# A change to a kernel

A Trainium2 kernel in Tile for eight cores. Each change is traced through the code before it is run; then its result is given, and at the end why.

## The inputs

From the reference program:

~~~python
kernel_name = 'mk_perceiver_d1_seqx_r4_73dd31'
~~~

The reference program's inputs, by name, type and shape, before any split over the cores:

~~~text
x: bfloat16 [1, 128, 512]
ctx_2048: bfloat16 [1, 12544, 512]
mask_BxS2_ff1: bfloat16 [1, 12544]
L0_xattn_Wq: bfloat16 [512, 512]
L0_xattn_bq: bfloat16 [512]
L0_xattn_Wk: bfloat16 [512, 512]
L0_xattn_bk: bfloat16 [512]
L0_xattn_Wv: bfloat16 [512, 512]
L0_xattn_bv: bfloat16 [512]
L0_xattn_Wqf: bfloat16 [64, 32]
L0_xattn_Wkf: bfloat16 [64, 32]
L0_xattn_Wo: bfloat16 [512, 512]
L0_xattn_bo: bfloat16 [512]
L0_attn_w_qkv: bfloat16 [1536, 512]
L0_attn_w_swiglu: bfloat16 [4096, 512]
L0_attn_w_out: bfloat16 [512, 2048]
L0_ffn_w_router: bfloat16 [2, 512]
L0_ffn_w_fc: bfloat16 [2, 2048, 512]
L0_ffn_w_proj: bfloat16 [2, 512, 2048]
~~~

## The kernel

This version passes the check below. Lines that stand in the diff are not repeated here, as marked.

~~~python
# ... lines 1 to 3 stand in the diff
AF = mybir.ActivationFunctionType
OP = mybir.AluOpType
BF = mybir.dt.bfloat16
F32 = mybir.dt.float32
# ... lines 8 to 16 stand in the diff
    return {
        "x": (None, CORES, None),
        "ctx_2048": (None, CORES, None),
        "mask_BxS2_ff1": (None, CORES),
        "L0_xattn_Wq": (CORES, None),
        "L0_xattn_bq": (CORES,),
        "L0_xattn_bv": (CORES,),
        "L0_attn_w_out": (None, CORES),
        "L0_ffn_w_fc": (None, CORES, None),
        "L0_ffn_w_proj": (None, None, CORES),
    }
def kernel(tc, ins, outs):
    nc = tc.nc
    x_in = ins["x"][0]
    ctx = ins["ctx_2048"][0]
    mask = ins["mask_BxS2_ff1"]
    pid = nc.sync.partition_id()
    with (
        tc.sbuf_pool(name="sb", bufs=1) as sb,
# ... lines 36 to 41 stand in the diff
        idb = sb.tile([128, 128], BF, name="idb")
        make_identity(nc, idb[:])
        idf = sb.tile([128, 128], F32, name="idf")
        make_identity(nc, idf[:])
        ones = sb.tile([128, 128], BF, name="ones")
        nc.gpsimd.memset(ones[:], 1.0 / 512.0)
        tri = sb.tile([128, 128], BF, name="tri")
        make_upper_triangular(nc, tri[:], 1.0, True)
        kvs = sb.tile([128, 8, 66], BF, name="kvs")
        nc.gpsimd.memset(kvs[:], 0.0)
        def const_col(val, name):
            t = sb.tile([128, 1], F32, name=name)
            nc.gpsimd.memset(t[:], val)
            return t
# ... lines 56 to 64 stand in the diff
        def blocks_T(dst, X):
            nc.vector.transpose(
# ... lines 67 to 115 stand in the diff
        wout_n = sb.tile([128, 4, 256], BF, name="wout_n")
        nc.sync.dma_start(out=wout_n[:], in_=ins["L0_attn_w_out"][:, :].rearrange("(m p) h -> p m h", p=128))
# ... lines 118 to 308 stand in the diff
        oT = sb.tile([64, 128], BF, name="oT")
# ... lines 310 to 324 stand in the diff
        ss = sb.tile([128, 2], F32, name="ss")
        junk = sb.tile([128, 2, 64], F32, name="junk")
        for s in range(2):
# ... lines 328 to 366 stand in the diff
            for hc in range(2):
                for k in range(4):
# ... lines 369 to 414 stand in the diff
        for e in range(2):
            for hc in range(2):
# ... lines 417 to 436 stand in the diff
        for e in range(2):
            for hc in range(2):
                nc.tensor.matmul(pp[e][:], aT[:, e, hc], pjT[:, e, hc], start=(hc == 0), stop=(hc == 1))
        f0 = sb.tile([128, 512], F32, name="f0")
        nc.scalar.activation(f0[:], pp[0][:], AF.Copy, scale=gt[:, 0:1])
        fs = sb.tile([128, 512], BF, name="fs")
# ... lines 443 to 453 stand in the diff
        nc.scalar.copy(ob[:, 256:512], pout[:, 256:512])
        oa = sb.tile([128, 512], BF, name="oa")
        exchange(oa[:], ob[:], repeat="R t f -> S (R t) f")
        nc.sync.dma_start(out=outs[0][0], in_=oa[:])
~~~

## The check

Each version is built for the chip and then run in the instruction-level simulator with its race detector on. The run must end, and the outputs must be finite and agree with the reference within bounds. A version can fail by a data race, a semaphore race, a deadlock, NaN or inf, wrong values, a read of memory that it has not written, or a refusal by the build. The simulator fills memory that was never written with NaN and refuses most reads of bytes that still belong to an earlier tile. Tile gives a tile its slot at its first write; tiles of one tag take their slots in the order in which the code first writes them, while other ready work may be reordered; a deadlock over slots is found when the kernel is built.

## Change 1, to the kernel above

~~~diff
--- before.py
+++ after.py
@@ -1,3 +1,4 @@
+from contextlib import ExitStack
 import concourse.bass as bass
 from concourse import mybir
 from concourse.masks import make_identity, make_upper_triangular
@@ -8,9 +9,7 @@
 GROUPS = [list(range(8))]
 CORES = ("core_a", "core_b", "hbm")
 NTOK = 1568
-SB = 256
-NSB = 6
-REM = 32
+UNITS = (128, 256, 256, 32, 256, 256, 256, 128)
 EPS_LN = 1e-5
 EPS_RMS = 1.1920929e-07
 def input_shard_spec():
@@ -36,6 +35,7 @@
         tc.psum_pool(name="ps", bufs=1) as ps,
         nc.allow_non_contiguous_dma(reason="small vectors"),
         nc.allow_low_precision(reason="zeros and ones"),
+        ExitStack() as stack,
     ):
         def bank(tag, shape, dt=F32):
             return ps.tile(shape, dt, tag=tag, name=tag)
@@ -56,9 +56,11 @@
         eps_ln = const_col(EPS_LN, "eps_ln")
         eps_lr = const_col(EPS_RMS * EPS_LN, "eps_lr")
         eps_rm = const_col(EPS_RMS, "eps_rm")
-        def load_blocks(dst, src):
+        eps_y = const_col(1e-6, "eps_y")
+        def load_blocks(dst, src, engines=None):
             for i in range(4):
-                nc.sync.dma_start(
+                eng = nc.sync if engines is None else engines[i % len(engines)]
+                eng.dma_start(
                     out=dst[32 * i:32 * i + 32],
                     in_=src[:, 128 * i:128 * i + 128].rearrange("(j b) e -> b j e", b=32),
                 )
@@ -67,49 +69,79 @@
                 dst.rearrange("p c (j b) -> p j c b", b=32),
                 X.rearrange("p j (a c) -> p j c a", c=4),
             )
-        xg = []
-        def load_ctx(s):
-            X = sb.tile([128, SB // 32, 128], BF, name=f"xg{s}")
-            load_blocks(X, ctx[s * SB:(s + 1) * SB])
-            xg.append(X)
-        load_ctx(0)
+        def col4(ap, c):
+            return ap.rearrange("p (j c) -> p c j", c=4)[:, c]
+        starts = [sum(UNITS[:u]) for u in range(len(UNITS))]
+        xg = [sb.tile([128, n // 32, 128], BF, name=f"xg{u}") for u, n in enumerate(UNITS)]
+        ct = [sb.tile([128, 4, n], BF, name=f"ct{u}") for u, n in enumerate(UNITS)]
+        def load_ctx(u, engines=None):
+            load_blocks(xg[u], ctx[starts[u]:starts[u] + UNITS[u]], engines)
         wk_n = sb.tile([128, 4, 512], BF, name="wk_n")
-        for m in range(4):
-            nc.sync.dma_start(out=wk_n[:, m], in_=ins["L0_xattn_Wk"][128 * m:128 * m + 128])
+        def load_wk(eng, m):
+            eng.dma_start(out=wk_n[:, m], in_=ins["L0_xattn_Wk"][128 * m:128 * m + 128])
         wkf_n = sb.tile([64, 4, 32], BF, name="wkf_n")
-        nc.sync.dma_start(out=wkf_n[:, 0], in_=ins["L0_xattn_Wkf"][:, :])
         wqf_n = sb.tile([64, 2, 32], BF, name="wqf_n")
-        nc.sync.dma_start(out=wqf_n[:, 0], in_=ins["L0_xattn_Wqf"][:, :])
         rows = sb.tile([32, 128], BF, name="rows")
         nc.gpsimd.memset(rows[:], 0.0)
-        nc.sync.dma_start(out=rows[0:4, :], in_=ins["L0_xattn_bk"][:].rearrange("(m p) -> m p", p=128))
-        nc.sync.dma_start(out=rows[4:16, :], in_=mask[0, 0:1536].rearrange("(t p) -> t p", p=128))
-        nc.sync.dma_start(out=rows[16:17, 0:32], in_=mask[0:1, 1536:1568])
-        bo_c = sb.tile([128, 4], BF, name="bo_c")
-        nc.sync.dma_start(out=bo_c[:], in_=ins["L0_xattn_bo"][:].rearrange("(p c) -> p c", c=4))
-        wv_n = sb.tile([128, 4, 512], BF, name="wv_n")
-        for m in range(4):
-            nc.sync.dma_start(out=wv_n[:, m], in_=ins["L0_xattn_Wv"][128 * m:128 * m + 128])
-        load_ctx(1)
-        xrem = sb.tile([128, 1, 128], BF, name="xrem")
-        load_blocks(xrem, ctx[NSB * SB:NTOK])
+        nc.gpsimd.dma_start(out=wkf_n[:, 0], in_=ins["L0_xattn_Wkf"][:, :])
+        nc.gpsimd.dma_start(out=rows[0:4, :], in_=ins["L0_xattn_bk"][:].rearrange("(m p) -> m p", p=128))
+        tiles = []
+        for u, n in enumerate(UNITS):
+            for o in range(0, n, 128):
+                tiles.append((starts[u] + o, min(128, n)))
+        full_runs = []
+        for k, (t0, n) in enumerate(tiles):
+            if n == 128:
+                if full_runs and full_runs[-1][1] == k:
+                    full_runs[-1][1] = k + 1
+                else:
+                    full_runs.append([k, k + 1])
+            else:
+                krem = k
+                nc.gpsimd.dma_start(
+                    out=rows[4 + k:5 + k, :].rearrange("o (r a) -> o r a", r=4),
+                    in_=mask[0:1, t0:t0 + 32].rearrange("o (r a) -> o r a", r=1).to_broadcast([1, 4, 32]),
+                )
+        for k0, k1 in full_runs:
+            t0 = tiles[k0][0]
+            nc.gpsimd.dma_start(
+                out=rows[4 + k0:4 + k1, :],
+                in_=mask[0, t0:t0 + 128 * (k1 - k0)].rearrange("(t p) -> t p", p=128),
+            )
+        nc.gpsimd.dma_start(out=wqf_n[:, 0], in_=ins["L0_xattn_Wqf"][:, :])
         x_own = sb.tile([16, 512], BF, name="x_own")
-        nc.sync.dma_start(out=x_own[:], in_=x_in[:, :])
+        nc.gpsimd.dma_start(out=x_own[:], in_=x_in[:, :])
         bq_c = sb.tile([64, 1], BF, name="bq_c")
-        nc.sync.dma_start(out=bq_c[:], in_=ins["L0_xattn_bq"][:].rearrange("(p o) -> p o", o=1))
+        nc.gpsimd.dma_start(out=bq_c[:], in_=ins["L0_xattn_bq"][:].rearrange("(p o) -> p o", o=1))
         bv_b = sb.tile([128, 64], BF, name="bv_b")
-        nc.sync.dma_start(
+        nc.gpsimd.dma_start(
             out=bv_b[:], in_=ins["L0_xattn_bv"][:].rearrange("(o f) -> o f", o=1).to_broadcast([128, 64])
         )
+        bo_c = sb.tile([128, 4], BF, name="bo_c")
+        nc.gpsimd.dma_start(out=bo_c[:], in_=ins["L0_xattn_bo"][:].rearrange("(p c) -> p c", c=4))
+        rt_n = sb.tile([2, 512], BF, name="rt_n")
+        nc.gpsimd.dma_start(out=rt_n[:], in_=ins["L0_ffn_w_router"][:, :])
+        load_wk(nc.sync, 0)
+        load_ctx(0, (nc.scalar, nc.sync))
+        load_wk(nc.scalar, 1)
+        load_wk(nc.sync, 2)
+        load_wk(nc.scalar, 3)
+        wv_x = sb.tile([128, 16, 128], BF, name="wv_x")
+        load_blocks(wv_x, ins["L0_xattn_Wv"])
+        load_ctx(1)
+        load_ctx(2)
+        load_ctx(3)
         wq_x = sb.tile([128, 2, 128], BF, name="wq_x")
         load_blocks(wq_x, ins["L0_xattn_Wq"])
-        for s in range(2, NSB):
-            load_ctx(s)
+        load_ctx(4)
         wo_x = sb.tile([128, 16, 128], BF, name="wo_x")
         load_blocks(wo_x, ins["L0_xattn_Wo"])
+        load_ctx(5)
         qkv_x = sb.tile([128, 6, 128], BF, name="qkv_x")
         for t in range(3):
             load_blocks(qkv_x[:, 2 * t:2 * t + 2], ins["L0_attn_w_qkv"][bass.ds(pid * 64 + 512 * t, 64)])
+        load_ctx(6)
+        load_ctx(7)
         sw_x = sb.tile([128, 16, 128], BF, name="sw_x")
         for t in range(2):
             load_blocks(sw_x[:, 8 * t:8 * t + 8], ins["L0_attn_w_swiglu"][bass.ds(pid * 256 + 2048 * t, 256)])
@@ -118,191 +150,237 @@
         fc_x = sb.tile([128, 16, 128], BF, name="fc_x")
         for e in range(2):
             load_blocks(fc_x[:, 8 * e:8 * e + 8], ins["L0_ffn_w_fc"][e])
-        rt_n = sb.tile([2, 512], BF, name="rt_n")
-        nc.sync.dma_start(out=rt_n[:], in_=ins["L0_ffn_w_router"][:, :])
         pj_n = sb.tile([128, 2, 4, 256], BF, name="pj_n")
         for e in range(2):
             nc.sync.dma_start(
                 out=pj_n[:, e], in_=ins["L0_ffn_w_proj"][e].rearrange("(m p) h -> p m h", p=128)
             )
-        def pi_cols(ap, c):
-            return ap.rearrange("p (j c) -> p c j", c=4)[:, c]
-        wkT = sb.tile([128, 4, 512], BF, name="wkT")
-        wvT = sb.tile([128, 4, 512], BF, name="wvT")
-        ct = [sb.tile([128, 4, SB], BF, name=f"ct{s}") for s in range(NSB)]
-        ctr = sb.tile([128, 4, REM], BF, name="ctr")
-        blocks_T(ct[0], xg[0])
-        for m in range(2):
-            nc.vector.tensor_copy(wkf_n[:, 1 + m], wkf_n[:, 0])
-        nc.vector.tensor_copy(wkf_n[:, 3], wkf_n[:, 0])
-        nc.vector.tensor_copy(wqf_n[:, 1], wqf_n[:, 0])
-        tpi = 0
-        def proj_T(dst, nat, m, copy):
-            t = bank("tp", [128, 4, 128], BF)
-            for c in range(4):
-                nc.tensor.transpose(t[:, c], pi_cols(nat[:, m], c), idb[:])
-            copy(dst[:, :, 128 * m:128 * m + 128], t[:])
-        for m in range(4):
-            proj_T(wkT, wk_n, m, nc.scalar.copy if m % 2 == 0 else nc.vector.tensor_copy)
-        t = bank("tp", [128, 4, 128], BF)
-        nc.tensor.transpose(t[:, 0, 0:64], wkf_n[:].rearrange("p r d -> p (r d)"), idb[0:64, 0:64])
-        nc.tensor.transpose(t[0:64, 1, 0:64], wqf_n[:].rearrange("p r d -> p (r d)"), idb[0:64, 0:64])
-        nc.tensor.transpose(t[:, 2, 0:32], rows[:], idb[0:32, 0:32])
-        wkfT = sb.tile([128, 64], BF, name="wkfT")
-        nc.vector.tensor_copy(wkfT[:], t[:, 0, 0:64])
-        wqfT = sb.tile([64, 64], BF, name="wqfT")
-        nc.vector.tensor_copy(wqfT[:], t[0:64, 1, 0:64])
-        cols = sb.tile([128, 32], F32, name="cols")
-        nc.vector.tensor_copy(cols[:], t[:, 2, 0:32])
-        for m in range(4):
-            proj_T(wvT, wv_n, m, nc.scalar.copy if m % 2 == 0 else nc.vector.tensor_copy)
-        va = sb.tile([128, 13, 16, 33], BF, name="va")
-        for k in range(13):
-            n = 128 if k < 12 else REM
-            nc.gpsimd.tensor_copy(va[0:n, k, :, 32], cols[0:n, 4 + k:5 + k].to_broadcast([n, 16]))
-        def norm_T(xT, name, scale, eps, residual=False):
-            xx = sb.tile([128, 4, 2, 16], BF, name=name + "_xx")
-            nc.vector.tensor_copy(xx[:, :, 0], xT)
-            nc.scalar.activation(xx[:, :, 1], xT, AF.Square)
-            st = bank("tp", [128, 2, 16])
-            for c in range(4):
-                nc.tensor.matmul(st[:], ones[:], xx[:, c], start=(c == 0), stop=(c == 3))
-            mean = sb.tile([128, 16], F32, name=name + "_mean")
-            nc.vector.tensor_copy(mean[:], st[:, 0])
-            var = sb.tile([128, 16], F32, name=name + "_var")
-            nc.vector.tensor_tensor(var[:], mean[:], mean[:], OP.mult)
-            nc.vector.tensor_tensor(var[:], st[:, 1], var[:], OP.subtract)
-            var0 = sb.tile([128, 16], F32, name=name + "_var0")
-            nc.vector.tensor_scalar(var0[:], var[:], 0.0, None, OP.max)
-            xc = sb.tile([128, 4, 16], F32, name=name + "_xc")
-            nc.vector.tensor_tensor(xc[:], xT, mean[:].rearrange("p (o t) -> p o t", o=1).to_broadcast([128, 4, 16]), OP.subtract)
-            nc.scalar.activation(var[:], var0[:], AF.Ln, scale=scale, bias=eps[:])
-            nc.scalar.activation(var[:], var[:], AF.Exp, scale=-0.5)
-            xn = sb.tile([128, 4, 16], BF, name=name + "_xn")
-            nc.vector.tensor_tensor(xn[:], xc[:], var[:].rearrange("p (o t) -> p o t", o=1).to_broadcast([128, 4, 16]), OP.mult)
-            if not residual:
-                return xn
-            v2 = sb.tile([128, 16], F32, name=name + "_v2")
-            nc.scalar.activation(v2[:], var0[:], AF.Ln, bias=eps_ln[:])
-            nc.scalar.activation(v2[:], v2[:], AF.Exp, scale=-0.5)
-            xr = sb.tile([128, 4, 16], F32, name=name + "_xr")
-            nc.gpsimd.tensor_tensor(xr[:], xc[:], v2[:].rearrange("p (o t) -> p o t", o=1).to_broadcast([128, 4, 16]), OP.mult)
-            nc.gpsimd.tensor_tensor(xr[:], xr[:], xT, OP.add)
-            return xn, xr
         def exchange(dst, src, **pattern):
             with tc.collective(replica_groups=GROUPS, shared_outs=[dst], sems=1) as cc:
                 (recv,) = cc.sems
                 inc = cc.remote_dma_broadcast_einops(dst, src, remote_sem=recv, **pattern)
                 cc.wait_inc(recv, inc, acquire=[dst])
-        kt = [sb.tile([128, 4, SB], BF, name=f"kt{s}") for s in range(2)]
+        def bc4(ap):
+            return ap.rearrange("p (o t) -> p o t", o=1).to_broadcast([128, 4, 16])
+        stack.enter_context(tc.manual_schedule(engines={
+            mybir.EngineType.PE, mybir.EngineType.Activation, mybir.EngineType.DVE}))
+        nc.scalar.preload_act_table_set("natural_log_exp_and_others")
+        wkT = sb.tile([128, 4, 512], BF, name="wkT")
+        wvT = sb.tile([128, 4, 512], BF, name="wvT")
+        wkfT = sb.tile([128, 64], BF, name="wkfT")
+        wqfT = sb.tile([64, 64], BF, name="wqfT")
+        cols = sb.tile([128, 32], F32, name="cols")
+        def proj_T(dst, nat, m, tag, copy):
+            t = bank(tag, [128, 4, 128], BF)
+            for c in range(4):
+                nc.tensor.transpose(t[:, c], col4(nat[:, m], c), idb[:])
+            copy(dst[:, :, 128 * m:128 * m + 128], t[:])
+        for m in range(3):
+            nc.vector.tensor_copy(wkf_n[:, 1 + m], wkf_n[:, 0])
+        proj_T(wkT, wk_n, 0, "kp0", nc.scalar.copy)
+        blocks_T(ct[0], xg[0])
+        t = bank("tp", [128, 4, 128], BF)
+        nc.tensor.transpose(t[:, 0, 0:64], wkf_n[:].rearrange("p r d -> p (r d)"), idb[0:64, 0:64])
+        nc.tensor.transpose(t[:, 2, 0:32], rows[:], idb[0:32, 0:32])
+        nc.vector.tensor_copy(cols[:], t[:, 2, 0:32])
+        proj_T(wkT, wk_n, 1, "kp1", nc.scalar.copy)
+        proj_T(wkT, wk_n, 2, "kp2", nc.vector.tensor_copy)
+        nc.vector.tensor_copy(wkfT[:], t[:, 0, 0:64])
+        proj_T(wkT, wk_n, 3, "kp3", nc.scalar.copy)
+        va = sb.tile([128, len(tiles), 16, 33], BF, name="va")
+        nc.gpsimd.memset(va[:, krem, :, 32], 0.0)
+        for k, (t0, n) in enumerate(tiles):
+            nc.gpsimd.tensor_copy(va[0:n, k, :, 32], cols[0:n, 4 + k:5 + k].to_broadcast([n, 16]))
+        kt = [sb.tile([128, 4, 256], BF, name=f"kt{s}") for s in range(2)]
         kp = [sb.tile([128, 2, 16, 64], BF, name=f"kp{s}") for s in range(2)]
         kvp = bank("kv", [128, 8, 33])
         state = {"first": True}
-        def emit_K(s, half, ctT, n, ktT):
-            p = bank("kt", [128, 2, SB])
+        def emit_K(u, half):
+            n, ktT = UNITS[u], kt[u % 2]
+            p = bank("kt", [128, 2, 256])
             for mm in range(2):
                 m = 2 * half + mm
                 for c in range(4):
-                    nc.tensor.matmul(p[:, mm, :n], wkT[:, c, 128 * m:128 * m + 128], ctT[:, c, :n],
+                    nc.tensor.matmul(p[:, mm, :n], wkT[:, c, 128 * m:128 * m + 128], ct[u][:, c, :n],
                                      start=(c == 0), stop=(c == 3))
             for mm in range(2):
                 m = 2 * half + mm
-                nc.scalar.activation(ktT[:, m, :n], p[:, mm, :n], AF.Identity, bias=cols[:, m:m + 1])
-        def emit_V(k, ctT, off, n):
+                if n == 32:
+                    nc.scalar.activation(
+                        ktT[:, m, 0:128].rearrange("p (r a) -> p r a", r=4),
+                        p[:, mm, 0:32].rearrange("p (r a) -> p r a", r=1).to_broadcast([128, 4, 32]),
+                        AF.Identity, bias=cols[:, m:m + 1])
+                else:
+                    nc.scalar.activation(ktT[:, m, :n], p[:, mm, :n], AF.Identity, bias=cols[:, m:m + 1])
+        def emit_V(u, i):
+            n = UNITS[u]
+            k = tiles.index((starts[u] + 128 * i, min(128, n)))
             p = bank("v", [128, 512])
             for c in range(4):
-                nc.tensor.matmul(p[:n], ctT[:, c, off:off + n], wvT[:, c], start=(c == 0), stop=(c == 3))
-            nc.vector.tensor_scalar(va[0:n, k, :, 0:32], p[:n].rearrange("p (h d) -> p h d", d=32),
-                                    cols[0:n, 4 + k:5 + k], None, OP.mult)
-        def emit_kp(ktT, kpT, nt, n):
+                if n == 32:
+                    nc.tensor.matmul(p[32 * c:32 * c + 32], ct[u][:, c, 0:32], wvT[:, c], start=True, stop=True)
+                else:
+                    nc.tensor.matmul(p[:], ct[u][:, c, 128 * i:128 * i + 128], wvT[:, c], start=(c == 0), stop=(c == 3))
+            nc.vector.tensor_scalar(va[:, k, :, 0:32], p[:].rearrange("p (h d) -> p h d", d=32),
+                                    cols[:, 4 + k:5 + k], None, OP.mult)
+        def emit_kp(u, split):
+            nt = max(1, UNITS[u] // 128)
+            ktT, kpT = kt[u % 2], kp[u % 2]
             pb = [bank(f"kp{i}", [128, 2, 4, 64]) for i in range(4)]
             for t in range(nt):
                 for m in range(4):
                     for i in range(4):
-                        nc.tensor.matmul(pb[i][:n, t, m], ktT[32 * i:32 * i + 32, m, 128 * t:128 * t + n],
+                        nc.tensor.matmul(pb[i][:, t, m], ktT[32 * i:32 * i + 32, m, 128 * t:128 * t + 128],
                                          wkfT[32 * i:32 * i + 32, :], start=True, stop=True)
             for i in range(4):
-                o = kpT[:n].rearrange("p t (m i) f -> p t m i f", i=4)[:, 0:nt, :, i]
-                nc.scalar.activation(o, pb[i][:n, 0:nt], AF.Relu)
-        def emit_kv(kpT, nt, n, k0, last):
+                o = kpT[:].rearrange("p t (m i) f -> p t m i f", i=4)[:, 0:nt, :, i]
+                if split and i % 2:
+                    nc.vector.tensor_scalar(o, pb[i][:, 0:nt], 0.0, None, OP.max)
+                else:
+                    nc.scalar.activation(o, pb[i][:, 0:nt], AF.Relu)
+        def emit_kv(u):
+            nt, kpT = max(1, UNITS[u] // 128), kp[u % 2]
             for t in range(nt):
+                k = tiles.index((starts[u] + 128 * t, min(128, UNITS[u])))
                 for h in range(16):
                     r, odd = h // 2, h % 2
-                    fin = last and t == nt - 1
-                    nc.tensor.matmul(kvp[64 * odd:64 * odd + 64, r], kpT[:n, t, h], va[0:n, k0 + t, h],
-                                     start=state["first"] and r == 0, stop=fin,
+                    nc.tensor.matmul(kvp[64 * odd:64 * odd + 64, r], kpT[:, t, h], va[:, k, h],
+                                     start=state["first"] and r == 0, stop=u == len(UNITS) - 1,
                                      skip_group_check=True)
                 state["first"] = False
-        units = [(ct[s], SB, 2, 128, 2 * s) for s in range(NSB)]
-        units.insert(2, (ctr, REM, 1, REM, 12))
-        src = [xg[s] for s in range(NSB)]
-        src.insert(2, xrem)
-        prev = None
-        with tc.manual_schedule(engines={mybir.EngineType.PE}):
-            for u, (ctT, n, nt, tn, k0) in enumerate(units):
-                if u + 1 < len(units):
-                    blocks_T(units[u + 1][0], src[u + 1])
-                ktT, kpT = kt[u % 2], kp[u % 2]
-                emit_K(u, 0, ctT, n, ktT)
-                emit_V(k0, ctT, 0, tn)
-                emit_K(u, 1, ctT, n, ktT)
-                if prev is not None:
-                    emit_kv(*prev, False)
-                emit_kp(ktT, kpT, nt, tn)
-                if nt == 2:
-                    emit_V(k0 + 1, ctT, 128, tn)
-                prev = (kpT, nt, tn, k0)
-            emit_kv(*prev, True)
-        t = bank("tp", [128, 4, 16], BF)
-        for c in range(4):
-            nc.tensor.transpose(t[:, c], pi_cols(x_own[:], c), idb[0:16, 0:16])
         xT = sb.tile([128, 4, 16], F32, name="xT")
-        nc.vector.tensor_copy(xT[:], t[:])
-        xn0 = norm_T(xT[:], "n0", 1.0, eps_ln)
+        xb = sb.tile([128, 4, 16], F32, name="xb")
+        def norm_a(xT, name):
+            x16 = sb.tile([128, 4, 16], BF, name=name + "_x16")
+            nc.vector.tensor_copy(x16[:], xT)
+            return x16
+        def norm_b(xT, x16, name):
+            st = bank("tp", [128, 16])
+            for c in range(4):
+                nc.tensor.matmul(st[:], ones[:], x16[:, c], start=(c == 0), stop=(c == 3))
+            xc = sb.tile([128, 4, 16], F32, name=name + "_xc")
+            nc.vector.tensor_tensor(xc[:], xT, bc4(st[:]), OP.subtract)
+            xq = sb.tile([128, 4, 16], BF, name=name + "_xq")
+            nc.scalar.activation(xq[:], xc[:], AF.Square)
+            return xc, xq
+        def norm_c(xc, xq, name, scale, eps, residual=None):
+            vr = bank("tp", [128, 16])
+            for c in range(4):
+                nc.tensor.matmul(vr[:], ones[:], xq[:, c], start=(c == 0), stop=(c == 3))
+            rs = sb.tile([128, 16], F32, name=name + "_rs")
+            nc.scalar.activation(rs[:], vr[:], AF.Ln, scale=scale, bias=eps[:])
+            nc.scalar.activation(rs[:], rs[:], AF.Exp, scale=-0.5)
+            xn = sb.tile([128, 4, 16], BF, name=name + "_xn")
+            nc.vector.tensor_tensor(xn[:], xc[:], bc4(rs[:]), OP.mult)
+            if residual is None:
+                return xn
+            v2 = sb.tile([128, 16], F32, name=name + "_v2")
+            nc.scalar.activation(v2[:], vr[:], AF.Ln, bias=eps_ln[:])
+            nc.scalar.activation(v2[:], v2[:], AF.Exp, scale=-0.5)
+            xr = sb.tile([128, 4, 16], F32, name=name + "_xr")
+            nc.gpsimd.tensor_tensor(xr[:], xc[:], bc4(v2[:]), OP.mult)
+            nc.gpsimd.tensor_tensor(xr[:], xr[:], residual, OP.add)
+            return xn, xr
+        wqT = sb.tile([128, 4, 64], BF, name="wqT")
+        woT = sb.tile([128, 4, 512], BF, name="woT")
+        qkvT = sb.tile([128, 4, 192], BF, name="qkvT")
+        swT = sb.tile([128, 4, 512], BF, name="swT")
+        fcT = sb.tile([128, 4, 512], BF, name="fcT")
         xn0a = sb.tile([128, 4, 128], BF, name="xn0a")
-        exchange(xn0a[:], xn0[:], repeat="R p c t -> S p c (R t)")
-        xb = sb.tile([128, 4, 16], F32, name="xb")
-        nc.vector.tensor_tensor(xb[:], xT[:], bo_c[:].rearrange("p (c o) -> p c o", o=1).to_broadcast([128, 4, 16]), OP.add)
-        wqT = sb.tile([128, 4, 64], BF, name="wqT")
-        blocks_T(wqT, wq_x)
         bqf = sb.tile([64, 1], F32, name="bqf")
-        nc.vector.tensor_copy(bqf[:], bq_c[:])
         bvf = sb.tile([128, 2, 32], F32, name="bvf")
-        nc.vector.tensor_copy(bvf[:].rearrange("p a b -> p (a b)"), bv_b[:])
-        pq = bank("tp", [64, 128])
-        for c in range(4):
-            nc.tensor.matmul(pq[:], wqT[:, c], xn0a[:, c], start=(c == 0), stop=(c == 3))
         qT = sb.tile([64, 128], BF, name="qT")
-        nc.scalar.activation(qT[:], pq[:], AF.Identity, bias=bqf[:])
-        pqf = bank("tp", [128, 128])
         qpT = sb.tile([128, 128], BF, name="qpT")
-        for h in range(2):
-            nc.tensor.matmul(pqf[64 * h:64 * h + 64], wqfT[32 * h:32 * h + 32], qT[32 * h:32 * h + 32], start=True, stop=True)
-        nc.scalar.activation(qpT[:], pqf[:], AF.Relu)
-        woT = sb.tile([128, 4, 512], BF, name="woT")
-        blocks_T(woT, wo_x)
-        qkvT = sb.tile([128, 4, 192], BF, name="qkvT")
-        blocks_T(qkvT, qkv_x)
-        swT = sb.tile([128, 4, 512], BF, name="swT")
-        blocks_T(swT, sw_x)
-        fcT = sb.tile([128, 4, 512], BF, name="fcT")
-        blocks_T(fcT, fc_x)
+        sel = sb.tile([128, 16], BF, name="sel")
+        q = {}
+        def task_x():
+            nc.vector.tensor_copy(wqf_n[:, 1], wqf_n[:, 0])
+            t = bank("tp", [128, 4, 64], BF)
+            for c in range(4):
+                nc.tensor.transpose(t[:, c, 0:16], col4(x_own[:], c), idb[0:16, 0:16])
+            nc.vector.tensor_copy(xT[:], t[:, :, 0:16])
+            nc.vector.tensor_copy(bqf[:], bq_c[:])
+            nc.vector.tensor_copy(bvf[:].rearrange("p a b -> p (a b)"), bv_b[:])
+            nc.vector.tensor_tensor(xb[:], xT[:], bo_c[:].rearrange("p (c o) -> p c o", o=1).to_broadcast([128, 4, 16]), OP.add)
+            q["x16"] = norm_a(xT[:], "n0")
+            nc.vector.tensor_reduce(sel[:], idb[:].rearrange("p (r t) -> p t r", t=16), mybir.AxisListType.X, OP.add)
+        def task_n1():
+            q["xc"] = norm_b(xT[:], q["x16"], "n0")
+        def task_n2():
+            xn0 = norm_c(*q["xc"], "n0", 1.0, eps_ln)
+            exchange(xn0a[:], xn0[:], repeat="R p c t -> S p c (R t)")
+            t = bank("tp", [64, 64], BF)
+            nc.tensor.transpose(t[:], wqf_n[:].rearrange("p r d -> p (r d)"), idb[0:64, 0:64])
+            nc.vector.tensor_copy(wqfT[:], t[:])
+        def task_q():
+            pq = bank("tp", [64, 128])
+            for c in range(4):
+                nc.tensor.matmul(pq[:], wqT[:, c], xn0a[:, c], start=(c == 0), stop=(c == 3))
+            nc.scalar.activation(qT[:], pq[:], AF.Identity, bias=bqf[:])
+        def task_qf():
+            pqf = bank("tp", [128, 128])
+            for h in range(2):
+                nc.tensor.matmul(pqf[64 * h:64 * h + 64], wqfT[32 * h:32 * h + 32], qT[32 * h:32 * h + 32], start=True, stop=True)
+            nc.scalar.activation(qpT[:], pqf[:], AF.Relu)
+        side = {
+            1: [task_x],
+            2: [task_n1, lambda: blocks_T(wqT, wq_x)],
+            3: [task_n2],
+            4: [lambda: blocks_T(woT[:, :, 0:256], wo_x[:, 0:8]), lambda: blocks_T(woT[:, :, 256:512], wo_x[:, 8:16]), task_q],
+            5: [lambda: blocks_T(qkvT, qkv_x), lambda: nc.gpsimd.tensor_scalar(qkvT[:, :, 0:64], qkvT[:, :, 0:64], -1.0, None, OP.mult), task_qf],
+            6: [lambda: blocks_T(swT[:, :, 0:256], sw_x[:, 0:8]), lambda: blocks_T(swT[:, :, 256:512], sw_x[:, 8:16])],
+        }
+        last = len(UNITS) - 1
+        for u, n in enumerate(UNITS):
+            emit_K(u, 0)
+            if u == 0:
+                blocks_T(wvT[:, :, 0:256], wv_x[:, 0:8])
+                blocks_T(wvT[:, :, 256:512], wv_x[:, 8:16])
+                emit_K(u, 1)
+                emit_V(u, 0)
+                blocks_T(ct[1], xg[1])
+                emit_kp(u, False)
+                continue
+            emit_V(u, 0)
+            if u < last:
+                blocks_T(ct[u + 1], xg[u + 1])
+            emit_K(u, 1)
+            emit_kv(u - 1)
+            emit_kp(u, u == last)
+            if n == 256:
+                emit_V(u, 1)
+            for task in side.get(u, ()):
+                task()
+        emit_kv(last)
         nc.vector.tensor_copy(kvs[0:64, :, 0:33], kvp[0:64])
         nc.scalar.copy(kvs[64:128, :, 33:66], kvp[64:128])
         kvr = sb.tile([128, 8, 66], BF, name="kvr")
         exchange(kvr[:], kvs[:], rearrange="R p S f -> S p R f")
+        woutT = sb.tile([128, 2, 512], BF, name="woutT")
+        pjT = sb.tile([128, 2, 2, 512], BF, name="pjT")
+        rtT = sb.tile([128, 4, 2], BF, name="rtT")
+        def fill_T(dst, blk, tag, copy):
+            t = bank(tag, [128, 4, 128], BF)
+            for m in range(4):
+                nc.tensor.transpose(t[:, m], blk(m), idb[:])
+            copy(dst.rearrange("p (m o) -> p m o", m=4), t[:])
+        fill_T(woutT[:, 0], lambda m: wout_n[:, m, 0:128], "kp0", lambda o, i: nc.vector.tensor_scalar(o, i, 0.5, None, OP.mult))
+        fill_T(woutT[:, 1], lambda m: wout_n[:, m, 128:256], "kp1", lambda o, i: nc.scalar.mul(o, i, 0.5))
+        t = bank("kp2", [128, 4, 2], BF)
+        for c in range(4):
+            nc.tensor.transpose(t[:, c], col4(rt_n[:], c), idb[0:2, 0:2])
+        nc.vector.tensor_copy(rtT[:, :, 1:2], t[:, :, 1:2])
+        nc.vector.tensor_scalar(rtT[:, :, 0:1], t[:, :, 0:1], -1.0, None, OP.mult)
         po = bank("kt", [128, 2, 33])
         for r in range(8):
             nc.tensor.matmul(po[:], qpT[:], kvr[:, r], start=(r == 0), stop=(r == 7))
-        den = sb.tile([128, 2, 1], F32, name="den")
-        nc.vector.tensor_copy(den[:], po[:, :, 32:33])
         rin = sb.tile([128, 2, 1], F32, name="rin")
-        nc.vector.tensor_scalar(rin[:], den[:], 1e-8, None, OP.add)
+        o1 = sb.tile([128, 2, 32], F32, name="o1")
+        o2 = sb.tile([128, 2, 32], BF, name="o2")
+        nc.vector.tensor_scalar(rin[:], po[:, :, 32:33], 1e-8, None, OP.add)
+        for h in range(2):
+            nc.vector.scalar_tensor_tensor(o1[:, h], bvf[:, h], po[:, h, 32:33], po[:, h, 0:32], OP.mult, OP.add)
         nc.vector.reciprocal(rin[:], rin[:])
-        o1 = sb.tile([128, 2, 32], F32, name="o1")
-        nc.vector.tensor_tensor(o1[:], bvf[:], den[:].to_broadcast([128, 2, 32]), OP.mult)
-        nc.vector.tensor_tensor(o1[:], po[:, :, 0:32], o1[:], OP.add)
-        o2 = sb.tile([128, 2, 32], BF, name="o2")
         nc.vector.tensor_tensor(o2[:], o1[:], rin[:].to_broadcast([128, 2, 32]), OP.mult)
         pt = bank("v", [64, 128], BF)
         nc.tensor.transpose(pt[:], o2[:].rearrange("p a b -> p (a b)"), idb[:])
@@ -310,15 +388,25 @@
         nc.vector.tensor_copy(oT[:], pt[:])
         oTr = sb.tile([128, 4, 16], BF, name="oTr")
         exchange(oTr[:], oT[:], rearrange="R (p c) (S t) -> S (R p) c t", sizes={"c": 4, "p": 16, "t": 16})
+        for hc in range(2):
+            fill_T(pjT[:, 0, hc], lambda m: pj_n[:, 0, m, 128 * hc:128 * hc + 128], f"kp{hc}",
+                   nc.vector.tensor_copy if hc else nc.scalar.copy)
+        blocks_T(fcT[:, :, 0:128], fc_x[:, 0:4])
         py = bank("kt", [128, 4, 16])
         for m in range(4):
             for k in range(4):
-                nc.tensor.matmul(py[:, m], pi_cols(woT[:, k], m), oTr[:, k], start=(k == 0), stop=(k == 3))
+                nc.tensor.matmul(py[:, m], col4(woT[:, k], m), oTr[:, k], start=(k == 0), stop=(k == 3))
+        x16 = sb.tile([128, 4, 16], BF, name="x16")
+        nc.vector.tensor_tensor(x16[:], py[:], xb[:], OP.add)
         x1 = sb.tile([128, 4, 16], F32, name="x1")
         nc.vector.tensor_tensor(x1[:], py[:], xb[:], OP.add)
-        xn1, xr1 = norm_T(x1[:], "n1", 1.0 + EPS_RMS, eps_lr, True)
+        xc, xq = norm_b(x1[:], x16, "n1")
+        xn1, xr1 = norm_c(xc, xq, "n1", 1.0 + EPS_RMS, eps_lr, x1[:])
         xn1a = sb.tile([128, 4, 128], BF, name="xn1a")
         exchange(xn1a[:], xn1[:], repeat="R p c t -> S p c (R t)")
+        for hc in range(2):
+            fill_T(pjT[:, 1, hc], lambda m: pj_n[:, 1, m, 128 * hc:128 * hc + 128], f"kp{hc}",
+                   nc.vector.tensor_copy if hc else nc.scalar.copy)
         pqkv = bank("v", [128, 3, 64])
         for c in range(4):
             nc.tensor.matmul(pqkv[:].rearrange("p s d -> p (s d)"), xn1a[:, c], qkvT[:, c], start=(c == 0), stop=(c == 3))
@@ -328,39 +416,32 @@
             nc.scalar.activation(junk[:, s], pqkv[:, s], AF.Square, accum_out=ss[:, s:s + 1])
         ssa = sb.tile([128, 8, 2], F32, name="ssa")
         exchange(ssa[:], ss[:], repeat="R p f -> S p R f")
+        blocks_T(fcT[:, :, 128:256], fc_x[:, 4:8])
         rq = sb.tile([128, 2], F32, name="rq")
         nc.vector.tensor_reduce(rq[:], ssa[:].rearrange("p r s -> p s r"), mybir.AxisListType.X, OP.add)
         nc.scalar.activation(rq[:], rq[:], AF.Ln, scale=1.0 / 512.0, bias=eps_rm[:])
         nc.scalar.activation(rq[:], rq[:], AF.Exp, scale=-0.5)
-        nrq = sb.tile([128, 1], F32, name="nrq")
-        nc.vector.tensor_scalar(nrq[:], rq[:, 0:1], -1.0, None, OP.mult)
-        wf = sb.tile([128, 64], F32, name="wf")
-        nc.scalar.activation(wf[:], pqkv[:, 1], AF.Exp, scale=rq[:, 1:2])
         wb = sb.tile([128, 2, 64], BF, name="wb")
-        nc.vector.tensor_copy(wb[:, 1], wf[:])
-        nc.vector.tensor_tensor(wb[:, 0], pqkv[:, 2], wf[:], OP.mult)
+        nc.scalar.activation(wb[:, 1], pqkv[:, 1], AF.Exp, scale=rq[:, 1:2])
+        nc.vector.tensor_tensor(wb[:, 0], pqkv[:, 2], wb[:, 1], OP.mult)
         eq = sb.tile([128, 64], F32, name="eq")
-        nc.scalar.activation(eq[:], pqkv[:, 0], AF.Exp, scale=nrq[:])
-        pe_ = bank("tp", [64, 128])
-        nc.tensor.transpose(pe_[:], eq[:], idf[:])
+        nc.scalar.activation(eq[:], pqkv[:, 0], AF.Exp, scale=rq[:, 0:1])
+        nc.scalar.activation(eq[:], eq[:], AF.Ln, bias=1.0)
         pc = bank("kt", [64, 2, 128])
         for s in (1, 0):
             nc.tensor.matmul(pc[:, s], wb[:, s], tri[:], start=True, stop=True)
-        eT = sb.tile([64, 128], F32, name="eT")
-        nc.vector.tensor_scalar(eT[:], pe_[:], 1.0, None, OP.add)
+        pe_ = bank("tp", [64, 128])
+        nc.tensor.transpose(pe_[:], eq[:], idf[:])
         dn = sb.tile([64, 128], F32, name="dn")
-        nc.vector.scalar_tensor_tensor(dn[:], pc[:, 1], 1e-6, eT[:], OP.add, OP.mult)
-        nc.vector.reciprocal(dn[:], dn[:])
+        nc.scalar.activation(dn[:], pc[:, 1], AF.Ln, bias=eps_y[0:64])
+        nc.vector.tensor_tensor(dn[:], pe_[:], dn[:], OP.add)
+        nc.scalar.activation(dn[:], dn[:], AF.Exp, scale=-1.0)
         yT = sb.tile([64, 128], BF, name="yT")
         nc.vector.tensor_tensor(yT[:], pc[:, 0], dn[:], OP.mult)
         yTa = sb.tile([128, 4, 128], BF, name="yTa")
         exchange(yTa[:], yT[:], repeat="R (p c) t -> S (R p) c t", sizes={"c": 4, "p": 16})
-        woutT = sb.tile([128, 2, 512], BF, name="woutT")
-        for hc in range(2):
-            t = bank("tp", [128, 4, 128], BF)
-            for m in range(4):
-                nc.tensor.transpose(t[:, m], wout_n[:, m, 128 * hc:128 * hc + 128], idb[:])
-            nc.vector.tensor_copy(woutT[:, hc].rearrange("p (m o) -> p m o", m=4), t[:])
+        nc.scalar.preload_act_table(AF.Tanh)
+        blocks_T(fcT[:, :, 256:384], fc_x[:, 8:12])
         pg = bank("kp0", [128, 2, 128])
         pu = bank("kp1", [128, 2, 128])
         for s, pp in ((1, pg), (0, pu)):
@@ -369,46 +450,39 @@
                     nc.tensor.matmul(pp[:, hc], swT[:, k, 256 * s + 128 * hc:256 * s + 128 * hc + 128], yTa[:, k],
                                      start=(k == 0), stop=(k == 3))
         ge = sb.tile([128, 2, 128], F32, name="ge")
-        nc.scalar.activation(ge[:], pg[:], AF.Exp, scale=-1.0)
-        nc.vector.tensor_scalar(ge[:], ge[:], 1.0, None, OP.add)
-        nc.vector.reciprocal(ge[:], ge[:])
+        nc.scalar.activation(ge[:], pg[:], AF.Tanh, scale=0.5)
+        nc.scalar.preload_act_table_set("natural_log_exp_and_others")
         gs = sb.tile([128, 2, 128], F32, name="gs")
-        nc.vector.tensor_tensor(gs[:], pg[:], ge[:], OP.mult)
+        nc.vector.scalar_tensor_tensor(gs[:], ge[:], 1.0, pg[:], OP.add, OP.mult)
         hT = sb.tile([128, 2, 128], BF, name="hT")
         nc.vector.tensor_tensor(hT[:], pu[:], gs[:], OP.mult)
         pz = bank("kp2", [128, 4, 128])
         for m in range(4):
             for hc in range(2):
-                nc.tensor.matmul(pz[:, m], pi_cols(woutT[:, hc], m), hT[:, hc], start=(hc == 0), stop=(hc == 1))
+                nc.tensor.matmul(pz[:, m], col4(woutT[:, hc], m), hT[:, hc], start=(hc == 0), stop=(hc == 1))
         zs = sb.tile([128, 8, 4, 16], BF, name="zs")
-        nc.vector.tensor_copy(zs[:].rearrange("p s m t -> p m s t")[:, 0:2], pz[:, 0:2].rearrange("p m (s t) -> p m s t", t=16))
-        nc.scalar.copy(zs[:].rearrange("p s m t -> p m s t")[:, 2:4], pz[:, 2:4].rearrange("p m (s t) -> p m s t", t=16))
+        zv = zs[:].rearrange("p s m t -> p m s t")
+        nc.vector.tensor_copy(zv[:, 0:2], pz[:, 0:2].rearrange("p m (s t) -> p m s t", t=16))
+        nc.scalar.copy(zv[:, 2:4], pz[:, 2:4].rearrange("p m (s t) -> p m s t", t=16))
         zr = sb.tile([128, 8, 64], BF, name="zr")
         exchange(zr[:], zs[:].rearrange("p s m t -> p s (m t)"), rearrange="R p S f -> S p R f")
+        blocks_T(fcT[:, :, 384:512], fc_x[:, 12:16])
         pzs = bank("kt", [128, 4, 16])
         for r in range(8):
             nc.tensor.matmul(pzs[:].rearrange("p c t -> p (c t)"), idb[:], zr[:, r], start=(r == 0), stop=(r == 7))
+        x26 = sb.tile([128, 4, 16], BF, name="x26")
+        nc.vector.tensor_tensor(x26[:], pzs[:], xr1[:], OP.add)
         x2 = sb.tile([128, 4, 16], F32, name="x2")
         nc.vector.tensor_tensor(x2[:], pzs[:], xr1[:], OP.add)
-        xn2 = norm_T(x2[:], "n2", 1.0, eps_ln)
+        xc, xq = norm_b(x2[:], x26, "n2")
+        xn2 = norm_c(xc, xq, "n2", 1.0, eps_ln)
         xn2a = sb.tile([128, 4, 128], BF, name="xn2a")
         exchange(xn2a[:], xn2[:], repeat="R p c t -> S p c (R t)")
-        rtT = sb.tile([128, 4, 2], BF, name="rtT")
-        t = bank("tp", [128, 4, 2], BF)
+        pout = bank("v", [16, 512])
         for c in range(4):
-            nc.tensor.transpose(t[:, c], pi_cols(rt_n[:], c), idb[0:2, 0:2])
-        nc.vector.tensor_copy(rtT[:], t[:])
-        pjT = sb.tile([128, 2, 2, 512], BF, name="pjT")
-        for e in range(2):
-            for hc in range(2):
-                t = bank("tp", [128, 4, 128], BF)
-                for m in range(4):
-                    nc.tensor.transpose(t[:, m], pj_n[:, e, m, 128 * hc:128 * hc + 128], idb[:])
-                (nc.vector.tensor_copy if hc else nc.scalar.copy)(pjT[:, e, hc].rearrange("p (m o) -> p m o", m=4), t[:])
+            nc.tensor.matmul(col4(pout[:], c), x2[:, c], idf[:], start=(c == 0), stop=False, skip_group_check=True)
         pf = [bank("kp0", [128, 2, 128]), bank("kp1", [128, 2, 128])]
-        prt = bank("v", [128, 2])
-        for c in range(4):
-            nc.tensor.matmul(prt[:], xn2a[:, c], rtT[:, c], start=(c == 0), stop=(c == 3))
+        prt = bank("tp", [128, 1])
         aT = sb.tile([128, 2, 2, 128], BF, name="aT")
         lT = sb.tile([128, 2, 2, 128], BF, name="lT")
         lw = sb.tile([128, 2, 2, 128], BF, name="lw")
@@ -417,20 +491,21 @@
                 for k in range(4):
                     nc.tensor.matmul(pf[e][:, hc], fcT[:, k, 256 * e + 128 * hc:256 * e + 128 * hc + 128], xn2a[:, k],
                                      start=(k == 0), stop=(k == 3))
+            if e == 0:
+                for c in range(4):
+                    for s in range(2):
+                        nc.tensor.matmul(prt[:], xn2a[:, c], rtT[:, c, s:s + 1], start=(c + s == 0), stop=(c + s == 4))
             nc.scalar.activation(lT[:, e], pf[e][:], AF.Square)
             nc.vector.tensor_scalar(lw[:, e], pf[e][:], 0.0, 0.25, OP.is_ge, OP.max)
             nc.vector.tensor_tensor(aT[:, e], lT[:, e], lw[:, e], OP.mult)
-        lg = sb.tile([128, 2], F32, name="lg")
-        nc.vector.tensor_copy(lg[:], prt[:])
         dl = sb.tile([128, 1], F32, name="dl")
-        nc.vector.tensor_tensor(dl[:], lg[:, 1:2], lg[:, 0:1], OP.subtract)
         ad = sb.tile([128, 1], F32, name="ad")
-        nc.vector.tensor_scalar(ad[:], dl[:], -1.0, None, OP.mult)
-        nc.vector.tensor_tensor(ad[:], ad[:], dl[:], OP.max)
+        gt = sb.tile([128, 2], F32, name="gt")
+        nc.vector.tensor_copy(dl[:], prt[:])
+        nc.scalar.activation(ad[:], dl[:], AF.Abs)
         nc.scalar.activation(ad[:], ad[:], AF.Exp, scale=-1.0)
         nc.vector.tensor_scalar(ad[:], ad[:], 1.0, None, OP.add)
         nc.vector.reciprocal(ad[:], ad[:])
-        gt = sb.tile([128, 2], F32, name="gt")
         nc.vector.tensor_scalar(gt[:, 0:1], dl[:], 0.0, ad[:], OP.is_le, OP.mult)
         nc.vector.tensor_scalar(gt[:, 1:2], dl[:], 0.0, ad[:], OP.is_gt, OP.mult)
         pp = [bank("kp2", [128, 512]), bank("kp3", [128, 512])]
@@ -443,11 +518,6 @@
         nc.vector.scalar_tensor_tensor(fs[:], pp[1][:], gt[:, 1:2], f0[:], OP.mult, OP.add)
         fr = sb.tile([128, 512], BF, name="fr")
         exchange(fr[:], fs[:], rearrange="R (S t) f -> S (R t) f")
-        sel = sb.tile([128, 16], BF, name="sel")
-        nc.vector.tensor_reduce(sel[:], idb[:].rearrange("p (r t) -> p t r", t=16), mybir.AxisListType.X, OP.add)
-        pout = bank("kt", [16, 512])
-        for c in range(4):
-            nc.tensor.matmul(pi_cols(pout[:], c), x2[:, c], idf[:], start=(c == 0), stop=False, skip_group_check=True)
         nc.tensor.matmul(pout[:], sel[:], fr[:], start=False, stop=True, skip_group_check=True)
         ob = sb.tile([16, 512], BF, name="ob")
         nc.vector.tensor_copy(ob[:, 0:256], pout[:, 0:256])
~~~

### Trace

1. The diff in order:
   - `ExitStack` is imported. `UNITS` replaces `SB/NSB/REM`, and `eps_y` is added.
   - `load_blocks` takes an engine list. `xg` and `ct` become per-unit tiles.
   - The small loads move to the gpsimd queue, and `rows` gets a new mask layout. `wv_x` replaces `wv_n`.
   - `manual_schedule` now covers PE, ACT and DVE to the end. Weight transposes borrow banks kp0..kp3.
   - `emit_K/V/kp/kv` are rewritten, with a replicated 32-token unit. The norm is split into a/b/c, and `side` tasks are added.
   - `woutT`, `pjT` and `rtT` are filled early. The attention tail, gate, SwiGLU and router are rewritten. `pout` moves from "kt" to "v", and `prt` moves to "tp".

2. Token counts. 128+256+256+32+256+256+256+128 = 1568 = `NTOK`. `starts` = 0, 128, 384, 640, 672, 928, 1184, 1440. `tiles` has 1+2+2+1+2+2+2+1 = 13 entries, with `krem` = 5 at (640, 32). `full_runs` = [0,5] and [6,13]. The second run reads mask 672 to 672+896 = 1568 into rows 10..16, and the first reads 0..640 into rows 4..8. Row 9 gets mask 640..671 four times. Rows 17..31 are zeroed by the memset. `cols[:, 4+k]` therefore matches `tiles[k]`.

3. Does the 32-token unit still sum to the right kv? `emit_K` writes `ktT[:, m, 0:128]` as four copies of 32 columns, so `emit_kp` (nt = max(1, 0) = 1) gives feature rows repeated four times. `emit_V` writes `p[32*c:32*c+32]` with `start=True, stop=True`, so quadrant c holds the partial product for chunk c. Multiplying by the fourfold mask and contracting over 128 partitions sums the four partials into V. The denominator column must count once: `nc.gpsimd.memset(va[:, krem, :, 32], 0.0)` followed by a copy to `va[0:32, ...]` does that. All 128 rows are written. The PSUM rule that `first_mm` clears bank × quadrant means the four starts do not disturb each other, and each output start partition is a legal column tile.

4. Unit loop.
   - u=0: K half 0, the `wvT` transposes, K half 1, V(0,0) to k=0, `ct[1]`, kp to `kp[0]`.
   - u=1: V(1,0) to k=1, `ct[2]`, K half 1, `emit_kv(0)`, kp to `kp[1]`, V(1,1) to k=2.
   - u=3: `emit_kv(2)` uses k=3,4, both written in u=2.
   - u=7: V to k=12, `emit_kv(6)`, kp split over ACT and DVE, then `emit_kv(7)`.
   
   `kp[u % 2]` is rewritten only after `emit_kv(u-2)` was emitted. The kv bank starts only at the first t with r==0, once for partitions 0..63 and once for 64..127. Other r columns find cleared bits and overwrite. `stop` is set at u=7.

5. Can program order on three engines deadlock over the one-buffer PSUM tags? Here, where every PSUM tile's last access is a read, that needs a reader of an old tile emitted after the next tile's first write.
   - tp: the first `t` is read by `cols` and `wkfT`, with only kp1 and kp2 tiles in between. The next tp is `task_x`. `st` is consumed by `xc` before `vr`. `vr` is read by both `rs` and `v2` before `pe_`. `prt` follows n2's `vr`.
   - kt: K tiles, `po` (read by `rin` and `o1`), `py` (read by `x16` and `x1`), `pc`, `pzs`. Each one's last read precedes the next.
   - v: V tiles, `pt`, `pqkv` (last read by `eq`), `pout`.
   - kp0/kp1: `proj_T`, unit tiles, `woutT`, `pjT[:,0]`, `pjT[:,1]`, `pg/pu`, `pf`. Likewise kp2: the `rt_n` transposes, `pz`, `pp[0]`.
   
   Every dependency points backward in program order, so this closes.

6. Transposed layouts. `blocks_T` gives partition 32i+a, chunk c = feature 4p+c, the same order as `col4`. `wv_x` is [128,16,128]. Slices 0:8 fill output columns 0:256 and 8:16 fill 256:512. The `fcT` pieces use `fc_x` 0:4, 4:8, 8:12 and 12:16, all emitted before `pf`. `wvT`, `woT` and `swT` are likewise complete before use.

7. Tasks. `task_x` writes `wqf_n[:,1]`, `xT`, `xb`, `sel` and `x16` at u=1. `task_n1` and `task_n2` follow at u=2 and 3, and `wqfT` is written in `task_n2` before `task_qf` at u=5. `wqT` is written at u=2 and read at u=4, after the exchange of `xn0a`. `qkvT` is transposed on DVE, then its q part is negated by GpSimd in SBUF. `pqkv` reads it much later. No name is read before its writer.

8. Norm. The variance is now the mean of squared centred values, so it cannot be negative and dropping `var0`'s clamp is safe. `xc` takes one tensor from PSUM (`bc4(st[:])`), which is legal. `xr` on GpSimd uses only `xc`, `v2` and `x1`, all SBUF.

9. Attention tail. `scalar_tensor_tensor(o1[:, h], bvf[:, h], po[:, h, 32:33], po[:, h, 0:32], ...)` has two PSUM references. The Trainium skill's PSUM page limits VectorE to one PSUM tensor input and says pointer scalars do not count, so it is legal. The result is bv*den + po, as before.

10. Gate algebra. With -q in `pqkv[:,0]`, `eq` = exp(-q·rq), and Ln with `bias=1.0` gives ln(1+e). After the transpose, VectorE's `tensor_tensor` adds ln(pc+1e-6), and Exp at scale -1 gives 1/((pc+1e-6)(1+e)). The square sum ignores q's sign. RMS scaling bounds |q·rq| by √512 ≈ 22.6, so exp is finite. `pc[:,0]` and `pc[:,1]` are single complete matmuls, so the second start clears only bits. How the builder holds bias 1.0 is not printed, and no fault follows from it.

11. SwiGLU. (tanh(g/2)+1)·g = 2·silu(g), and `woutT` carries 0.5 in both halves, one by `nc.vector.tensor_scalar` and one by `nc.scalar.mul`. Is a wrong table active? `preload_act_table(AF.Tanh)` precedes the Tanh with no other ACT compute between. The natural-log set is reloaded after it and before the next Ln.

12. Router. `rtT[:, :, 0]` is negated. The eight N=1 matmuls start at c+s=0 and stop at c+s=4, reached only at c=3, s=1. The result is l1-l0, the old `dl`. Abs then Exp with -1 gives the old denominator.

13. `pout` in "v": the c=0 matmul clears the bank, c=1..3 overwrite their own strided columns, and the later `sel` matmul finds all 512 bits set and adds. Nothing else uses "v" in between.

14. Scope and queues. `stack` is entered last, so manual ordering ends before the pools close. The ACT-queue DMAs are emitted before it and read inputs only. SBUF: `wv_x` equals `wv_n` at 4 KiB per partition, and the growth elsewhere is small.

15. Forecast: no fault found. The riskiest new access is the replicated 32-token unit, closed by the `krem` memset and the per-quadrant `start=True, stop=True`. What remains is builder behaviour around the collectives inside the manual schedule, the table preloads and bias 1.0, none of it printed.

Verdict before the run: it passes the check (chance of passing: 79 in 100).

### Result

The version passed the check.

## Why change 1 passed

A near version was refused by the build:

~~~text
AssertionError: Memset output 0 (va_294) accesses 96 partitions starting at partition 32; an SBUF/PSUM operand of a non-DMA instruction must start at partition 0 (up to 128 partitions), 64 (up to 64) or 32 or 96 (up to 32)
~~~

From that version to this one:

~~~diff
--- before.py
+++ after.py
@@ -189,5 +189,5 @@
         proj_T(wkT, wk_n, 3, "kp3", nc.scalar.copy)
         va = sb.tile([128, len(tiles), 16, 33], BF, name="va")
-        nc.gpsimd.memset(va[32:128, krem, :, 32], 0.0)
+        nc.gpsimd.memset(va[:, krem, :, 32], 0.0)
         for k, (t0, n) in enumerate(tiles):
             nc.gpsimd.tensor_copy(va[0:n, k, :, 32], cols[0:n, 4 + k:5 + k].to_broadcast([n, 16]))
~~~

The place that could most easily break is the 32-token unit. It now fills 128 partitions: `p[32 * c:32 * c + 32]` holds one partial V per feature chunk, and `kp` holds the same 32 tokens four times. Contracting over 128 partitions adds the four partials, which is right for V. The denominator column `va[..., 32]` must count each token once, so it needs the mask on partitions 0 to 31 and zero on 32 to 127.

`nc.gpsimd.memset(va[:, krem, :, 32], 0.0)` zeroes the whole column. The later copy `va[0:n, k, :, 32]` with n = 32 then writes the mask. Tile orders these overlapping writes, and both start at partition 0, so each Q7 core rewrites only its own partitions.

The near version zeroed just the needed rows, `va[32:128, krem, :, 32]`. The builder refused it: "accesses 96 partitions starting at partition 32". The rule, from the message, is that an SBUF/PSUM operand of a non-DMA instruction starting at 32 or 96 spans at most 32 partitions. That differing line is the only one shown. Leaving the memset out entirely is not run; by the code, 32 to 127 of that column would then have no writer.

The per-chunk matmul outputs keep the same rule: starts 0, 32, 64 and 96, with 32 partitions each.

The trace in hindsight. The forecast was right. Step 3 decided it: it tied the once-only denominator to the `krem` memset and the copy to `va[0:32, ...]`, and step 15 named that as the riskiest access. Step 3 checked the start partitions of the matmul outputs but did not say why one memset may not cover just partitions 32 to 127, which is exactly what the near version got wrong. The pass settles, for build and simulator, the doubts left in steps 10 and 15: the constant bias 1.0, the table preloads, and collectives inside the manual schedule. Those rested on unprinted builder behaviour. Nothing about the chip is settled.

To carry over. When a short unit is replicated over all partitions, check that any column which must count once is zero on the extra rows, and that the zeroing operand's start partition and span are allowed: at most 32 partitions from a start of 32 or 96, per the message.
